# A change to a kernel

A Trainium2 kernel in Tile for eight cores. Each change is traced through the code before it is run; then its result is given, and at the end why.

## The inputs

From the reference program:

~~~python
kernel_name = 'mk_conv_attn_hybrid_d2_conv_nchw256_bb8e4e'
~~~

The reference program's inputs, by name, type and shape, before any split over the cores:

~~~text
x: bfloat16 [8, 256, 64, 64]
L0_conv_W_reduce: bfloat16 [64, 256]
L0_conv_W_proj: bfloat16 [256, 64]
L1_attn_W_qkv: bfloat16 [256, 384]
L1_attn_W_out: bfloat16 [128, 256]
L1_attn_b_out: bfloat16 [256]
L1_ffn_gate_w: bfloat16 [256, 8]
L1_ffn_gate_b: bfloat16 [8]
L1_ffn_w1: bfloat16 [8, 256, 1024]
L1_ffn_b1: bfloat16 [8, 1024]
L1_ffn_w2: bfloat16 [8, 1024, 256]
L1_ffn_b2: bfloat16 [8, 256]
~~~

## The kernel

This version passes the check below. Parts that the changes do not touch are left out, as marked.

~~~python
from contextlib import ExitStack
import numpy as np
import ml_dtypes
from concourse import mybir
import concourse.bass as bass
from concourse.bass_types import dram_disjoint_views
from concourse.libnrt import PhysicalAddress, get_dma_mask_from_physical, logical_to_physical_core_id
F32 = mybir.dt.float32
BF = mybir.dt.bfloat16
I32 = mybir.dt.int32
U32 = mybir.dt.uint32
ACT = mybir.ActivationFunctionType
ALU = mybir.AluOpType
AX = mybir.AxisListType.X
ET = mybir.EngineType
bf16 = ml_dtypes.bfloat16
SEGS = [(0, 4), (4, 8), (12, 8), (20, 8), (28, 4)]
NSEG = len(SEGS)
CH = 256
NSLOT = 1024 + CH
CAPT = 5120.0
def input_shard_spec():
    return {"x": (("core_a", "core_b", "hbm"), None, None, None)}
# ... lines 24 to 41 left out
def _npad():
    rot = (np.arange(4096) + 64) % 4096
    y, x = rot // 64, rot % 64
    ny = np.minimum(y + 3, 63) - np.maximum(y - 3, 0) + 1
    nx = np.minimum(x + 3, 63) - np.maximum(x - 3, 0) + 1
    return (49 - ny * nx).astype(np.float32).reshape(32, 128).T.copy()
def kernel(tc, ins, outs):
    nc = tc.nc
    PE, V, S, G = nc.tensor, nc.vector, nc.scalar, nc.gpsimd
# ... lines 51 to 68 left out
    xd = [nc.dram_tensor(f"xd{s}", (128 * n, 256), BF) for s, (_, n) in enumerate(SEGS)]
    yd = [nc.dram_tensor(f"yd{s}", (128 * n, 256), BF) for s, (_, n) in enumerate(SEGS)]
    S.preload_act_table_set("natural_log_exp_and_others")
    with tc.sbuf_pool(name="const", bufs=1) as cp, tc.sbuf_pool(name="small", bufs=2) as sp:
        PS = {}
        def psf(shape, name):
            t = PS["p"].tile([128, 512], F32, name=name, tag="ps")
            return t
        def psb(name):
            t = PS["p"].tile([128, 1024], BF, name=name, tag="ps")
            return t
        cb = cp.tile([128, 384], BF, name="cb")
        cf = cp.tile([128, 256], F32, name="cf")
# ... lines 82 to 84 left out
        mk = cp.tile([128, 8], F32, name="mk")
        x1t = cp.tile([128, 32, 256], BF, name="x1t")
        w1s = cp.tile([128, 8, 2, 1024], BF, name="w1s")
        w2s = cp.tile([128, 8, 8, 256], BF, name="w2s")
        b1s = cp.tile([128, 64], F32, name="b1s")
        b2s = cp.tile([128, 16], F32, name="b2s")
        bo = cp.tile([128, 256], BF, name="bo")
        bog = cp.tile([128, 8], F32, name="bog")
        sumg = cp.tile([128, 8], F32, name="sumg")
        gb = cp.tile([128, 8], BF, name="gb")
        G1 = cp.tile([128, 32, 8], F32, name="G1")
        LG = cp.tile([128, 32, 8], F32, name="LG")
        oh = cp.tile([128, 32, 8], BF, name="oh")
        prb = cp.tile([128, 32], F32, name="prb")
        posn = cp.tile([128, 32], F32, name="posn")
        scl = cp.tile([128, 32], F32, name="scl")
        rstd1 = cp.tile([128, 32], F32, name="rstd1")
        mv2 = cp.tile([128, 32, 2], F32, name="mv2")
        rstd2 = cp.tile([128, 32], F32, name="rstd2")
        nmr = cp.tile([128, 32], F32, name="nmr")
        eps5 = cp.tile([128, 1], F32, name="eps5")
        V.memset(eps5[:], 1e-5)
        segc = cp.tile([128, NSEG, 8], F32, name="segc")
        slot = cp.tile([128, 32], U32, name="slot")
        ireg = cp.tile([1, NSEG, 20], I32, name="ireg")
        Mb = cp.tile([128, 2, 264], BF, name="Mb")
        flag = cp.tile([1, 8], I32, name="flag")
        ovr = cp.tile([1, 4], I32, name="ovr")
        stf = cp.tile([1, NSEG, 8], F32, name="stf")
        nz = cp.tile([128, 2, 256], BF, name="nz")
        nm = cp.tile([128, 256], mybir.dt.uint16, name="nm")
        with tc.sbuf_pool(name="xp", bufs=1) as xp:
            x1c = xp.tile([128, 2, 4096], BF, name="x1c")
            xn2 = None
            with tc.sbuf_pool(name="ab", bufs=1) as ap, tc.sbuf_pool(name="pt", bufs=9) as ptp, \
                    tc.sbuf_pool(name="w", bufs=2) as wp, tc.psum_pool(name="ps", bufs=8) as pp:
                PS["p"] = pp
                xe = ap.tile([128, 2, 4160], BF, name="xe")
                xh = [x[0, h * 128:(h + 1) * 128].rearrange("c h w -> c (h w)") for h in range(2)]
                wr = ap.tile([64, 256], BF, name="wr")
                wpj = ap.tile([128, 2, 64], BF, name="wpj")
                KA = ap.tile([105, 4096], BF, name="KA")
                QA = ap.tile([105, 4096], BF, name="QA")
                wqkv = ap.tile([128, 2, 384], BF, name="wqkv")
                wout = ap.tile([128, 264], BF, name="wout")
                gw = ap.tile([128, 2, 9], BF, name="gw")
                boc = ap.tile([128, 2], BF, name="boc")
                b1r = ap.tile([64, 128], BF, name="b1r")
                b2r = ap.tile([16, 128], BF, name="b2r")
# ... lines 134 to 154 left out
                wrT = ap.tile([128, 2, 64], BF, name="wrT")
# ... lines 156 to 159 left out
                Vt = ap.tile([128, 32, 65], BF, name="Vt")
                V.memset(Vt[:, :, 64:65], 1.0)
                em = ap.tile([128, 32], F32, name="em")
                pad = ap.tile([128, 32], F32, name="pad")
                G.memset(em[:], 0.0)
                crs = [ap.tile([128, 4, 128], BF, name=f"cr{i}") for i in range(2)]
                for i in range(2):
                    G.memset(crs[i][:], 0.0)
                PT = {}
                PTe = [ap.tile([128, 512], BF, name=f"pte{i}") for i in range(2)]
                kv = ap.tile([128, 32, 257], BF, name="kv")
                G.memset(kv[:, :, 256:257], 1.0)
                rmx = ap.tile([128, 4, 128], BF, name="rmx")
                FN = {}
                def feat(g):
# ... lines 175 to 183 left out
                    sq = wp.tile([128, 8, 64], F32, name="sq")
                    S.activation(out=sq[:], in_=t[:].rearrange("p (i r) -> p i r", i=8), func=ACT.Square)
                    ss = sp.tile([128, 8], F32, name="ss")
                    V.tensor_reduce(out=ss[:], in_=sq[:], axis=AX, op=ALU.add)
                    sc = sp.tile([128, 8], F32, name="sc")
# ... lines 189 to 191 left out
                    fn = ap.tile([128, 8, 65], BF, name=f"fn{g}")
                    mm = sp.tile([128, 8], F32, name="mm")
# ... lines 194 to 198 left out
                def feat_t(g):
# ... lines 200 to 206 left out
                    if g == 0:
                        S.copy(KA[0:64, cs], t[0:64, :])
                    else:
                        nc.sync.dma_start(out=KA[0:64, cs], in_=QA[0:64, cs])
                    V.tensor_tensor(out=pad[0:64, js], in0=em[64:128, js], in1=npad[0:64, js], op=ALU.mult)
                    lo = g * 8
                    if g > 0:
                        V.tensor_tensor(out=pad[64:128, lo - 1:lo + 7], in0=em[0:64, js], in1=npad[64:128, lo - 1:lo + 7], op=ALU.mult)
                    else:
                        V.tensor_tensor(out=pad[64:128, 0:7], in0=em[0:64, 1:8], in1=npad[64:128, 0:7], op=ALU.mult)
                        V.tensor_tensor(out=pad[64:128, 31:32], in0=em[0:64, 0:1], in1=npad[64:128, 31:32], op=ALU.mult)
                def s_chunk(i):
# ... lines 219 to 223 left out
                    p = PTe[i] if i < 2 else ptp.tile([128, 512], BF, name="pt")
# ... lines 225 to 234 left out
                def st_s(c):
                    for i in range(0 if c == 0 else 4 * c + 2, min(32, 4 * c + 6)):
                        s_chunk(i)
                def st_pv(c):
# ... lines 239 to 247 left out
                    den = sp.tile([128, 4], F32, name="den")
# ... lines 249 to 253 left out
                CT = {}
                XQ = {}
                def st_ct(c):
                    t = psb("crT")
                    for a in range(4):
                        PE.transpose(t[:, a * 128:(a + 1) * 128], crs[c % 2][:, a, :], ident)
                    corrT = wp.tile([128, 512], BF, name="corrT")
                    S.copy(corrT[:], t[:, 0:512])
                    CT[c] = corrT
                def st_x1(c):
# ... lines 264 to 272 left out
                    xq = wp.tile([128, 2, 512], BF, name="xsq")
                    G.tensor_tensor(out=xq[:], in0=x1c[:, :, cs], in1=x1c[:, :, cs], op=ALU.mult)
                    XQ[c] = xq
                def st_tm(c):
# ... lines 277 to 292 left out
                    mean = sp.tile([128, 4], F32, name="mean1")
                    var = sp.tile([128, 4], F32, name="var1")
# ... lines 295 to 304 left out
                def st_kv(c):
# ... lines 306 to 316 left out
                    if c == 0:
                        V.tensor_copy(rmx[:], kv[:, js, 0:128])
                    else:
                        V.tensor_tensor(out=rmx[:], in0=rmx[:], in1=kv[:, js, 0:128], op=ALU.max)
                wpT = ap.tile([128, 256], BF, name="wpT")
                wqT = ap.tile([128, 256], BF, name="wqT")
                wkv = ap.tile([128, 2, 256], BF, name="wkv")
                woT = ap.tile([128, 2, 128], BF, name="woT")
                bob = ap.tile([128, 2, 128], BF, name="bob")
                def prep1():
                    G.memset(wpT[64:128, :], 0.0)
                    t = psb("tw")
                    for h in range(2):
                        PE.transpose(t[0:64, h * 128:h * 128 + 128], wpj[:, h, :], ident)
                    V.tensor_copy(wpT[0:64, :], t[0:64, 0:256])
                def prep2():
                    t = psb("tw")
                    PE.transpose(t[:, 0:64], b1r[:], ident[0:64, 0:64])
                    PE.transpose(t[:, 64:80], b2r[:], ident[0:16, 0:16])
                    V.tensor_copy(b1s[:], t[:, 0:64])
                    V.tensor_copy(b2s[:], t[:, 64:80])
                    t = psb("tw")
                    for h in range(2):
                        PE.transpose(t[:, h * 128:h * 128 + 128], wqkv[:, h, 0:128], ident)
                    qm = sp.tile([128, 1], F32, name="qm")
                    V.tensor_reduce(out=qm[:], in_=t[:, 0:256], axis=AX, op=ALU.add)
                    V.tensor_scalar(out=qm[:], in0=qm[:], scalar1=1.0 / 256, scalar2=None, op0=ALU.mult)
                    V.tensor_scalar(out=wqT[:], in0=t[:, 0:256], scalar1=qm[:], scalar2=None, op0=ALU.subtract)
                    t = psf(None, "tw")
                    for h in range(2):
                        PE.matmul(t[:, 0:256], ones, wqkv[:, h, 128:384], start=(h == 0), stop=(h == 1))
                    for h in range(2):
                        V.scalar_tensor_tensor(out=wkv[:, h, :], in0=t[:, 0:256], scalar=-1.0 / 256,
                                               in1=wqkv[:, h, 128:384], op0=ALU.mult, op1=ALU.add)
                    t = psb("tw")
                    for h in range(2):
                        PE.transpose(t[:, h * 128:h * 128 + 128], wout[:, h * 128:(h + 1) * 128], ident)
                    V.tensor_copy(woT[:], t[:, 0:256].rearrange("p (h r) -> p h r", h=2))
                    t = psf(None, "tw")
                    for h in range(2):
                        PE.matmul(t[:, 0:8], woT[:, h, :], gw[:, h, 0:8], start=(h == 0), stop=(h == 1))
                    V.tensor_copy(wout[:, 256:264], t[:, 0:8])
                    t = psf(None, "tw")
                    for h in range(2):
                        PE.matmul(t[:, 0:8], ones, gw[:, h, 0:8], start=(h == 0), stop=(h == 1))
                    V.tensor_copy(sumg[:], t[:, 0:8])
                    t = psf(None, "tw")
                    for h in range(2):
                        V.tensor_scalar(out=bob[:, h, :], in0=ones, scalar1=boc[:, h:h + 1], scalar2=None, op0=ALU.mult)
                    for h in range(2):
                        PE.matmul(t[:, 0:8], bob[:, h, :], gw[:, h, 0:8], start=(h == 0), stop=(h == 1))
                    V.tensor_copy(bog[:], t[:, 0:8])
                feat(0)
                feat(1)
                feat_t(0)
                prep1()
                feat(2)
                feat_t(1)
                st_s(0)
                feat(3)
                feat_t(2)
                feat_t(3)
                for n in range(1, 11):
                    if n - 1 < 8:
                        st_pv(n - 1)
                    if n >= 3:
                        st_kv(n - 3)
                    if n - 1 < 8:
                        st_ct(n - 1)
                    if n < 8:
                        st_s(n)
                    if n - 1 < 8:
                        st_x1(n - 1)
                    if n == 1:
                        prep2()
                    if 0 <= n - 2 < 8:
                        st_tm(n - 2)
                for e in range(8):
                    G.tensor_copy(w1s[0:1, e, 0, 0:1], QA[0:1, 4095:4096])
                    G.tensor_copy(w2s[0:1, e, 0, 0:1], QA[0:1, 4095:4096])
                    nc.sync.dma_start(out=w1s[:, e], in_=ins["L1_ffn_w1"][e].rearrange("(k p) f -> p k f", k=2))
                    nc.sync.dma_start(out=w2s[:, e], in_=ins["L1_ffn_w2"][e].rearrange("(t p) d -> p t d", p=128))
                V.tensor_tensor(out=rmx[:, 0:2], in0=rmx[:, 0:2], in1=rmx[:, 2:4], op=ALU.max)
                V.tensor_tensor(out=rmx[:, 0], in0=rmx[:, 0], in1=rmx[:, 1], op=ALU.max)
                t = psb("rT")
                PE.transpose(t[:, 0:128], rmx[:, 0], ident)
                mx = sp.tile([128, 1], F32, name="mx")
                V.tensor_reduce(out=mx[:], in_=t[:, 0:128], axis=AX, op=ALU.max)
                dg = ap.tile([128, 128], BF, name="dg")
                V.tensor_scalar(out=dg[:], in0=ident, scalar1=mx[:], scalar2=None, op0=ALU.mult)
                t = psf(None, "mb")
                PE.matmul(t[:, 0:128], ones, dg[:], start=True, stop=True)
                mxb = ap.tile([128, 128], BF, name="mxb")
                V.tensor_copy(mxb[:], t[:, 0:128])
                cx = psf(None, "ctx")
                for c in range(8):
                    js = slice(4 * c, 4 * c + 4)
                    ek = ptp.tile([128, 4, 128], BF, name="pt")
                    V.tensor_tensor(out=ek[:], in0=kv[:, js, 0:128], in1=mxb[:].unsqueeze(1).to_broadcast([128, 4, 128]), op=ALU.subtract)
                    S.activation(out=ek[:], in_=ek[:], func=ACT.Exp)
                    for a in range(4):
                        j = 4 * c + a
                        PE.matmul(cx[:, 0:129], ek[:, a, :], kv[:, j, 128:257], start=(j == 0), stop=(j == 31))
                rec = sp.tile([128, 1], F32, name="rec")
                V.reciprocal(out=rec[:], in_=cx[:, 128:129])
                V.tensor_scalar(out=rec[:], in0=rec[:], scalar1=float(32 ** -0.5), scalar2=None, op0=ALU.mult)
                Bm = ap.tile([128, 128], BF, name="Bm")
                V.scalar_tensor_tensor(out=Bm[:], in0=cx[:, 0:128], scalar=rec[:], in1=bmask, op0=ALU.mult, op1=ALU.mult)
                t = psf(None, "t2")
                PE.matmul(t[:, 0:256], Bm[:], wqT[:], start=True, stop=True)
                T2 = ap.tile([128, 256], BF, name="T2")
                V.tensor_copy(T2[:], t[:, 0:256])
                for h in range(2):
                    t = psf(None, "M")
                    PE.matmul(t[:, 0:264], T2[:, h * 128:(h + 1) * 128], wout[:], start=True, stop=True)
                    V.tensor_copy(Mb[:, h, :], t[:, 0:264])
            pin = tc.keep_in_program_order
            with tc.sbuf_pool(name="ff", bufs=1) as fp, tc.sbuf_pool(name="hp", bufs=2) as hp, \
                    tc.sbuf_pool(name="hmp", bufs=4) as hmp, \
                    tc.psum_pool(name="ps2", bufs=3) as pp2, tc.psum_pool(name="psh", bufs=3) as pph, \
                    tc.psum_pool(name="psy", bufs=2) as ppy:
                PS["p"] = pp2
                xTs = [fp.tile([128, 2, NSLOT], BF, name=f"xT{i}") for i in range(2)]
                yTs = [fp.tile([128, 2, NSLOT], BF, name=f"yT{i}") for i in range(2)]
                ys_ = [fp.tile([128, 2, CH], BF, name=f"ys{i}") for i in range(2)]
                def init_pads():
                    for i in range(2):
                        G.memset(ys_[i][:], 0.0)
                        G.memset(xTs[i][:, :, 512:NSLOT], 0.0)
                def b3(a, n):
                    return a.unsqueeze(1).to_broadcast([128, n, 8])
                def b8(a, n):
                    return a.unsqueeze(2).to_broadcast([128, n, 8])
                SM = {}
                def attn(s):
                    j0, TPS = SEGS[s]
                    n8 = TPS * 8
                    js = slice(j0, j0 + TPS)
                    s1 = sp.tile([128, 8], F32, name="s1")[:, 0:TPS]
                    s2 = sp.tile([128, 8], F32, name="s2")[:, 0:TPS]
                    g2 = psf(None, "g2")
                    for i in range(TPS):
                        j = j0 + i
                        xa = [x1c[:, h, 128 * j:128 * j + 128] for h in range(2)]
                        if i % 2 == 0:
                            t = psf(None, "A")
                        tt = t[:, (i % 2) * 256:(i % 2) * 256 + 256]
                        for h in range(2):
                            PE.matmul(tt, xa[h], Mb[:, h, 0:256], start=(h == 0), stop=(h == 1), skip_group_check=True)
                        for h in range(2):
                            PE.matmul(g2[:, i * 8:i * 8 + 8], xa[h], Mb[:, h, 256:264], start=(h == 0), stop=(h == 1), skip_group_check=True)
                        V.scalar_tensor_tensor(out=x1t[:, j, :], in0=tt, scalar=rstd1[:, j:j + 1],
                                               in1=x1t[:, j, :], op0=ALU.mult, op1=ALU.add, accum_out=s1[:, i:i + 1])
                        junk = hp.tile([128, 256], BF, name="junk")
                        S.activation(out=junk[:], in_=x1t[:, j, :], func=ACT.Square, accum_out=s2[:, i:i + 1])
                        yield
                    mean, rs = mv2[:, js, 0], rstd2[:, js]
                    V.tensor_scalar(out=mean, in0=s1[:], scalar1=1.0 / 256, scalar2=None, op0=ALU.mult)
                    msq = sp.tile([128, 8], F32, name="msq")[:, 0:TPS]
                    V.tensor_tensor(out=msq[:], in0=mean, in1=mean, op=ALU.mult)
                    yield
                    V.scalar_tensor_tensor(out=msq[:], in0=s2[:], scalar=1.0 / 256, in1=msq[:], op0=ALU.mult, op1=ALU.subtract)
                    V.tensor_scalar(out=msq[:], in0=msq[:], scalar1=0.0, scalar2=None, op0=ALU.max)
                    yield
                    S.activation(out=rs, in_=msq[:], func=ACT.Ln, bias=eps5[:])
                    S.activation(out=rs, in_=rs, func=ACT.Exp, scale=-0.5)
                    V.scalar_tensor_tensor(out=nmr[:, js], in0=mean, scalar=-1.0, in1=rs, op0=ALU.mult, op1=ALU.mult)
                    L = LG[:, js, :]
                    tmp = sp.tile([128, 8, 8], F32, name="tmp")[:, 0:TPS, :]
                    V.tensor_tensor(out=tmp[:], in0=g2[:, 0:n8].rearrange("p (a b) -> p a b", b=8), in1=b8(rstd1[:, js], TPS), op=ALU.mult)
                    yield
                    V.tensor_tensor(out=L, in0=G1[:, js, :], in1=tmp[:], op=ALU.add)
                    V.tensor_tensor(out=tmp[:], in0=b8(mean, TPS), in1=b3(sumg[:], TPS), op=ALU.mult)
                    yield
                    V.tensor_tensor(out=L, in0=L, in1=tmp[:], op=ALU.subtract)
                    V.tensor_tensor(out=L, in0=L, in1=b8(rs, TPS), op=ALU.mult)
                    yield
                    V.tensor_tensor(out=L, in0=L, in1=b3(gb[:], TPS), op=ALU.add)
                    mxl = sp.tile([128, 8], F32, name="mxl")[:, 0:TPS]
                    mx8 = sp.tile([128, 8], F32, name="mx8")[:, 0:TPS]
                    V.tensor_reduce(out=mxl[:], in_=L, axis=AX, op=ALU.max)
                    yield
                    V.tensor_tensor(out=tmp[:], in0=L, in1=b8(mxl[:], TPS), op=ALU.is_equal)
                    V.tensor_tensor(out=tmp[:], in0=tmp[:], in1=b3(emc, TPS), op=ALU.mult)
                    yield
                    V.tensor_reduce(out=mx8[:], in_=tmp[:], axis=AX, op=ALU.max)
                    o = oh[:, js, :]
                    V.tensor_tensor(out=o, in0=b3(emc, TPS), in1=b8(mx8[:], TPS), op=ALU.is_equal)
                    yield
                    os_ = sp.tile([128, 8], BF, name="os")
                    osf = sp.tile([128, 8], F32, name="osf")
                    V.tensor_reduce(out=osf[:], in_=o.rearrange("p a b -> p b a"), axis=AX, op=ALU.add)
                    yield
                    V.tensor_copy(os_[:], osf[:])
                    t = psf(None, "rk")
                    PE.matmul(t[:, 0:n8], tri, o, start=True, stop=False, skip_group_check=True)
                    for k in range(TPS - 1):
                        m = TPS - 1 - k
                        PE.matmul(t[:, (k + 1) * 8:n8], ones, oh[:, j0 + k, :].unsqueeze(1).to_broadcast([128, m, 8]),
                                  start=False, stop=(k == TPS - 2), skip_group_check=True)
                    t2 = psf(None, "ct")
                    PE.matmul(t2[:, 0:8], ones, os_[:], start=True, stop=True, skip_group_check=True)
                    PE.matmul(t2[:, 9:16], ones, os_[:, 0:1].to_broadcast([128, 7]), start=True, stop=False, skip_group_check=True)
                    for e in range(1, 7):
                        PE.matmul(t2[:, 9 + e:16], ones, os_[:, e:e + 1].to_broadcast([128, 7 - e]),
                                  start=False, stop=(e == 6), skip_group_check=True)
                    st8 = sp.tile([128, 8], F32, name="st8")
                    V.memset(st8[:, 0:1], 0.0)
                    yield
                    V.tensor_copy(st8[:, 1:8], t2[:, 9:16])
                    V.tensor_copy(segc[:, s, :], t2[:, 0:8])
                    yield
                    rk = sp.tile([128, 8, 8], F32, name="rk")[:, 0:TPS, :]
                    V.tensor_tensor(out=rk[:], in0=t[:, 0:n8].rearrange("p (a b) -> p a b", b=8), in1=o, op=ALU.mult)
                    V.tensor_reduce(out=posn[:, js], in_=rk[:], axis=AX, op=ALU.add)
                    yield
                    V.tensor_tensor(out=rk[:], in0=o, in1=b3(st8[:], TPS), op=ALU.mult)
                    sl = sp.tile([128, 8], F32, name="sl")[:, 0:TPS]
                    V.tensor_reduce(out=sl[:], in_=rk[:], axis=AX, op=ALU.add)
                    yield
                    V.tensor_tensor(out=slot[:, js], in0=sl[:], in1=posn[:, js], op=ALU.add)
                    yield
                    scat = []
                    xn2 = hp.tile([128, 8, 256], BF, name="xn2", bufs=3)
                    for i in range(TPS):
                        j = j0 + i
                        if i % 2:
                            S.activation(out=xn2[:, i, :], in_=x1t[:, j, :], func=ACT.Identity, scale=rstd2[:, j:j + 1], bias=nmr[:, j:j + 1])
                        else:
                            V.tensor_scalar(out=xn2[:, i, :], in0=x1t[:, j, :], scalar1=rstd2[:, j:j + 1], scalar2=nmr[:, j:j + 1], op0=ALU.mult, op1=ALU.add)
                        sc_ = nc.gpsimd.indirect_dma_start(
                            out=xd[s][:, :], out_offset=bass.IndirectOffsetOnAxis(ap=slot[:, j:j + 1], axis=0),
                            in_=xn2[:, i, :], in_offset=None)
                        for p_ in scat:
                            tc.declare_no_dep(sc_.ins, p_.ins, reason="slots are distinct")
                        scat.append(sc_)
                        yield
                    x_ = hp.tile([128, 8, 256], BF, name="xs")
                    ld_ = nc.sync.dma_start(out=x_[:, 0:TPS], in_=xd[s][:, :].rearrange("(i p) d -> p i d", p=128))
                    for p_ in scat:
                        tc.add_manual_dep(ld_.ins, p_.ins.name, mybir.DependencyInfo(
                            mybir.DependencyClass.Sync, mybir.DependencyReason.DATA), reason="all slots written")
                    SM[s] = x_
                    DUMP = TPS * 128
                    cn = segc[0:1, s, :]
                    V.tensor_copy(stf[:, s, :], st8[0:1, :])
                    has = sp.tile([1, 8], F32, name="has")
                    q1 = sp.tile([1, 8], F32, name="q1")
# ... lines 565 to 570 left out
                    mxn = sp.tile([1, 1], F32, name="mxn")
# ... lines 572 to 579 left out
                def load(s):
                    x_, xT = SM[s], xTs[s % 2]
                    TPS = SEGS[s][1]
                    for i in range(0, TPS, 4):
                        t = psb("xTp")
                        t4 = t[:].rearrange("p (h i k) -> p h i k", h=2, i=4)
                        for k in range(4):
                            for h in range(2):
                                pin(PE.transpose(t4[:, h, k, :], x_[:, i + k, h * 128:(h + 1) * 128], ident))
                        o = xT[:, :, i * 128:(i + 4) * 128]
                        ii = t[:].rearrange("p (h i) -> p h i", h=2)
                        if (i // 4) % 2:
                            S.copy(o, ii)
                        else:
                            V.tensor_copy(o, ii)
                        yield
# ... lines 596 to 599 left out
                IT = {}
                LAST = {}
                def item_begin(n, s, e):
                    xT = xTs[s % 2]
                    i = n % 4
                    dump = SEGS[s][1] * 128
                    st = nc.values_load(ireg[0:1, s, e:e + 1], engines=[ET.DVE], min_val=0, max_val=dump)
                    for kk, eng, sr in (("p", PE, psr), ("v", V, vsr), ("s", S, ssr)):
                        eng.reg_load(wr_[kk], ireg[0:1, s, 9 + e:10 + e])
                        eng.move_shape([sr[i]], [[(1, wr_[kk])]])
                    xq = hp.tile([128, 2, CH], BF, name="xq")
                    V.tensor_copy(xq[:], xT[:, :, bass.ds(st, CH)])
                    hm = hmp.tile([128, 8, CH], BF, name="hm")
                    bi1, bi2, we = b1s[:, e * 8:e * 8 + 8], b2s[:, e * 2:e * 2 + 2], slice(e, e + 1)
                    IT[n] = dict(s=s, e=e, st=st, xq=xq, hm=hm, b1=bi1, b2=bi2, we=we, a=psr[i], b=vsr[i], c=ssr[i])
                def item_l1(n, f):
                    d = IT[n]
                    t = (d["Hs"] if "Hs" in d else pph.tile([128, CH], F32, name="H", tag="ps"))[:]
# ... lines 618 to 622 left out
                    if f % 2 or f == 4:
                        S.activation(out=d["hm"][:, f, :].shape_from_register(d["c"]), in_=t.shape_from_register(d["c"]), func=ACT.Relu, bias=bi)
                    else:
                        LAST["v"] = V.tensor_scalar(out=d["hm"][:, f, :].shape_from_register(d["b"]), in0=t.shape_from_register(d["b"]),
                                                    scalar1=bi, scalar2=0.0, op0=ALU.add, op1=ALU.max)
                        LAST["bb"] = nc.cur_bb
                def item_l2(n, f):
                    d = IT[n]
                    if f == 0:
                        d["Y"] = d["Ys"] if "Ys" in d else ppy.tile([128, 2, CH], F32, name="Y", tag="ps")
# ... lines 633 to 637 left out
                    if f == 7:
                        yq = ys_[n % 2 if isinstance(n, int) else 0]
                        V.tensor_scalar(out=yq[:, 1, :].shape_from_register(d["b"]), in0=t[:, 1, :].shape_from_register(d["b"]),
                                        scalar1=d["b2"][:, 1:2], scalar2=None, op0=ALU.add)
                        S.activation(out=yq[:, 0, :].shape_from_register(d["c"]), in_=t[:, 0, :].shape_from_register(d["c"]), func=ACT.Identity, bias=d["b2"][:, 0:1])
                        V.tensor_copy(yTs[d["s"] % 2][:, :, bass.ds(d["st"], CH)], yq[:])
                def overflow(s):
                    DUMP = SEGS[s][1] * 128
                    anyo = nc.values_load(ireg[0:1, s, 8:9], engines=[ET.PE, ET.DVE, ET.Activation], min_val=0, max_val=1)
                    with tc.If(anyo != 0):
                        cn, st = segc[0:1, s, :], stf[0:1, s, :]
                        o8 = [sp.tile([1, 8], F32, name=f"o{k}") for k in range(4)]
# ... lines 650 to 657 left out
                        rr = sp.tile([1, 4], F32, name="rr")
                        off = sp.tile([1, 8], F32, name="off")
                        bx = sp.tile([128, 10], F32, name="bx")
                        xq = hp.tile([128, 2, CH], BF, name="xq")
                        hm = hmp.tile([128, 8, CH], BF, name="hm")
                        Hs = pph.tile([128, CH], F32, name="H", tag="ps")
                        Ys = ppy.tile([128, 2, CH], F32, name="Y", tag="ps")
# ... lines 665 to 695 left out
                def ydump(s):
                    yT = yTs[s % 2]
                    TPS = SEGS[s][1]
                    ys = hp.tile([128, 8, 256], BF, name="yr")
                    for i in range(0, TPS, 4):
                        t = psb("yTp")
                        t4 = t[:].rearrange("p (k d) -> p k d", k=4)
                        for k in range(4):
                            for h in range(2):
                                PE.transpose(t4[:, k, h * 128:(h + 1) * 128], yT[:, h, (i + k) * 128:(i + k + 1) * 128], ident)
                        if (i // 4) % 2:
                            S.copy(ys[:, i:i + 4, :], t4)
                        else:
                            V.tensor_copy(ys[:, i:i + 4, :], t4)
                        yield
                    nc.gpsimd.dma_start(out=yd[s][:, :].rearrange("(i p) d -> p i d", p=128), in_=ys[:, 0:TPS])
                    t = psf(None, "fl")
                    for i in range(0, TPS, 2):
                        PE.matmul(t[0:1, :], ones[:, 0:1], ys[:, i:i + 2, :].rearrange("p i d -> p (i d)"), start=(i == 0), stop=(i == TPS - 2))
                    yield
                    fl = sp.tile([1, 2], F32, name="fl")
                    V.tensor_reduce(out=fl[:, 0:1], in_=t[0:1, :], axis=AX, op=ALU.add)
                    V.tensor_tensor(out=fl[:, 1:2], in0=fl[:, 0:1], in1=fl[:, 0:1], op=ALU.subtract)
                    V.tensor_scalar(out=flag[:, s:s + 1], in0=fl[:, 1:2], scalar1=0.0, scalar2=None, op0=ALU.is_equal)
                    yield
                YG = {}
                def gather(s, c):
                    yg = hp.tile([128, 4, 256], BF, name="yg", bufs=3)
                    for a in range(4):
                        j = SEGS[s][0] + 4 * c + a
                        nc.gpsimd.indirect_dma_start(
                            out=yg[:, a, :], out_offset=None, in_=yd[s][:, :],
                            in_offset=bass.IndirectOffsetOnAxis(ap=slot[:, j:j + 1], axis=0))
                    YG[s, c] = yg
                    yield
                def combine(s, c):
                    yg = YG[s, c]
                    q = SEGS[s][0] // 4 + c
                    lds, (ok,) = nc.values_load_multi_w_load_instructions(flag[0:1, s:s + 1], engines=[ET.DVE], min_val=0, max_val=1)
                    if LAST.get("bb") is nc.cur_bb:
                        for i in lds:
                            tc.add_manual_dep(i.ins, LAST["v"].ins.name, mybir.DependencyInfo(
                                mybir.DependencyClass.NoSync, mybir.DependencyReason.DATA), reason="behind this step")
                    with tc.If(ok == 0):
                        for a in range(4):
                            y, sa = yg[:, a, :], scl[:, 4 * q + a:4 * q + a + 1]
                            V.tensor_scalar(out=nz[:, 0], in0=y, scalar1=sa, scalar2=None, op0=ALU.mult)
                            V.tensor_scalar(out=nz[:, 1], in0=nz[:, 0], scalar1=1e4, scalar2=-1e4, op0=ALU.min, op1=ALU.max)
                            V.memset(y, 0.0)
                            V.tensor_tensor(out=nm[:], in0=nz[:, 0], in1=nz[:, 0], op=ALU.is_equal)
                            V.copy_predicated(y, nm[:], nz[:, 1])
                            V.tensor_tensor(out=nz[:, 1], in0=nz[:, 0], in1=nz[:, 0], op=ALU.subtract)
                            V.tensor_scalar(out=nm[:], in0=nz[:, 1], scalar1=0.0, scalar2=None, op0=ALU.is_equal)
                            V.copy_predicated(y, nm[:], nz[:, 0])
                            V.memset(sa, 1.0)
                    oc = hp.tile([128, 1024], BF, name="oc")
                    t = psb("oTp")
                    t4 = t[:].rearrange("p (h k c) -> p h k c", h=2, k=4)
                    for a in range(4):
                        j = 4 * q + a
                        pin(V.scalar_tensor_tensor(out=yg[:, a, :], in0=yg[:, a, :], scalar=scl[:, j:j + 1],
                                                   in1=x1t[:, j, :], op0=ALU.mult, op1=ALU.add))
                        for h in range(2):
                            pin(PE.transpose(t4[:, h, a, :], yg[:, a, h * 128:(h + 1) * 128], ident))
                        yield
                    S.copy(oc[:], t[:])
                    ship(q, oc)
                    yield
                def out_cols(q, o, i):
                    if q < 7:
                        return [(o[..., 64 + 512 * q:576 + 512 * q], i)]
                    return [(o[..., 3648:4096], i[..., 0:448]), (o[..., 0:64], i[..., 448:512])]
                def recv(q, total):
                    cc.wait_inc(sems[q], total, acquire=[xi[q][:, :, :]])
                    for h in range(2):
                        o = out[1:8, h * 128:(h + 1) * 128].rearrange("r c h w -> r c (h w)")
                        for oo, ii in out_cols(q, o, xi[q][:, :, h * 512:(h + 1) * 512]):
                            nc.sync.dma_start(out=oo, in_=ii)
                def ship(q, oc, got=None):
                    for arm in tc.SwitchCoreId([ET.Pool, ET.SP]):
                        r = arm.logical % 8
                        node = arm.node_id_4
                        phys = [logical_to_physical_core_id(arm.logical - r + k, node) for k in range(8)]
                        if r == 0:
                            total = sum(bin(get_dma_mask_from_physical(p, phys[0])).count("1") for p in phys[1:])
                            if got is not None:
                                recv(got, total)
                            if oc is not None:
                                for h in range(2):
                                    o = out[0, h * 128:(h + 1) * 128].rearrange("c h w -> c (h w)")
                                    for oo, ii in out_cols(q, o, oc[:, h * 512:(h + 1) * 512]):
                                        nc.sync.dma_start(out=oo, in_=ii)
                        elif oc is not None:
                            dst = PhysicalAddress.from_phys(phys[0], node_id=node)
                            cc.remote_dma(xi[q][r - 1], oc[:], remote_sem=sems[q], pid=dst.pnc, routing_id=dst.rid,
                                          dma_engine_mask=get_dma_mask_from_physical(phys[r], phys[0]))
                def cap_send():
                    tot = sp.tile([128, 8], F32, name="tot")
                    V.tensor_copy(tot[:], segc[:, 0, :])
                    for s in range(1, NSEG):
                        V.tensor_tensor(out=tot[:], in0=tot[:], in1=segc[:, s, :], op=ALU.add)
                    inc = cc.remote_dma_broadcast_einops(ev[:], tot[:], remote_sem=sems[8], repeat="R p f -> S p R f")
                    cc.wait_inc(sems[8], inc, acquire=[ev[:]])
                    yield
                def cap_apply():
                    t = psf(None, "cnt")
                    PE.matmul(t[:, 0:8], ones[64:128, :], oh[64:128, 31, :], start=True, stop=True)
                    r0 = sp.tile([128, 8], F32, name="r0")
                    V.tensor_copy(r0[:], t[:, 0:8])
                    me = sp.tile([128, 8, 8], F32, name="me")
                    V.tensor_tensor(out=me[:], in0=ev[:], in1=mk[:].unsqueeze(2).to_broadcast([128, 8, 8]), op=ALU.mult)
                    for d in (4, 2, 1):
                        V.tensor_tensor(out=me[:, 0:d, :], in0=me[:, 0:d, :], in1=me[:, d:2 * d, :], op=ALU.add)
                    kp = sp.tile([128, 32], F32, name="kp")
                    run = sp.tile([128, 8], F32, name="run")
                    V.tensor_tensor(out=run[:], in0=me[:, 0, :], in1=r0[:], op=ALU.add)
                    for s in range(NSEG):
                        j0, TPS = SEGS[s]
                        js = slice(j0, j0 + TPS)
                        tmp = sp.tile([128, 8, 8], F32, name="tmp")[:, 0:TPS, :]
                        V.tensor_tensor(out=tmp[:], in0=oh[:, js, :], in1=b3(run[:], TPS), op=ALU.mult)
                        if s == NSEG - 1:
                            adj = sp.tile([128, 8], F32, name="adj")
                            V.tensor_tensor(out=adj[64:128, :], in0=me[64:128, 0, :], in1=segc[64:128, s, :], op=ALU.subtract)
                            V.tensor_tensor(out=adj[64:128, :], in0=adj[64:128, :], in1=r0[64:128, :], op=ALU.add)
                            V.tensor_tensor(out=tmp[64:128, TPS - 1, :], in0=oh[64:128, 31, :], in1=adj[64:128, :], op=ALU.mult)
                        yield
                        V.tensor_reduce(out=kp[:, js], in_=tmp[:], axis=AX, op=ALU.add)
                        V.tensor_tensor(out=run[:], in0=run[:], in1=segc[:, s, :], op=ALU.add)
                    V.tensor_tensor(out=kp[:], in0=kp[:], in1=posn[:], op=ALU.add)
                    V.tensor_scalar(out=kp[:], in0=kp[:], scalar1=CAPT - 0.5, scalar2=None, op0=ALU.is_lt)
                    V.tensor_tensor(out=scl[:], in0=kp[:], in1=prb[:], op=ALU.mult)
                ev = cp.tile([128, 8, 8], F32, name="evc")
                xi = [nc.dram_tensor(f"xi{q}", (7, 128, 1024), BF) for q in range(8)]
                stack = ExitStack()
                cc = stack.enter_context(tc.collective(
                    replica_groups=[list(range(8))], shared_outs=[ev[:]] + [t[:, :, :] for t in xi], sems=9))
                sems = cc.sems
                def run(g):
                    for _ in g:
                        pass
                run(attn(0))
                init_pads()
                run(attn(1))
                run(load(0))
                items = [(s, e) for s in range(NSEG) for e in range(8)]
                first = {}
                for n, (s, e) in enumerate(items):
                    first.setdefault(s, n)
                LAG = 2
                st_of = lambda s, e: (first[s] + e - 1) * 8
                def land(q):
                    ship(None, None, q)
                    yield
                lane_a = [(0, attn(2)), (st_of(1, 1), attn(3)), (0, attn(4)), (0, cap_send())]
                lane_b = [(36, load(1))]
                for s in range(NSEG - 1):
                    lane_b += [(st_of(s + 1, 1) + LAG + 4, ydump(s)), (0, gather(s, 0))]
                    if s == 1:
                        lane_b += [(st_of(2, 3), cap_apply()), (0, combine(0, 0)), (st_of(2, 6), land(0))]
                    if SEGS[s][1] > 4:
                        lane_b.append((0, gather(s, 1)))
                    if s + 2 < NSEG:
                        lane_b.append((st_of(s + 1, 4), load(s + 2)))
                    if s > 0:
                        q = SEGS[s][0] // 4
                        if s > 1:
                            lane_b.append((st_of(s + 1, 5), land(q - 1)))
                        lane_b.append((st_of(s + 1, 6) + 4, combine(s, 0)))
                        if s < 3:
                            lane_b.append((st_of(s + 1, 8) + 4, land(q)))
                            lane_b.append((st_of(s + 2, 1) + 2, combine(s, 1)))
                        else:
                            lane_b.append((st_of(s + 1, 8), combine(s, 1)))
                lanes = [lane_a, lane_b]
                def step(now, force=None):
                    for bg in lanes:
                        while bg:
                            t0, g = bg[0]
                            if t0 > now and force is None:
                                break
                            if force is not None and not any(g_ is force for _, g_ in bg):
                                break
                            try:
                                next(g)
                                if force is None:
                                    break
                            except StopIteration:
                                bg.pop(0)
                                if g is force:
                                    break
                need = {}
                for t0, g in lane_b:
                    if g.__name__ == "load":
                        need[len(need) + 1] = g
                overflow(0)
                item_begin(0, *items[0])
                for f in range(8):
                    item_l1(0, f)
                total = len(items) * 8
                for k in range(total + LAG):
                    i1 = k + 8
                    if i1 < total:
                        n, f = divmod(i1, 8)
                        if f == 0:
                            s, e = items[n]
                            if e == 0 and any(g is need[s] for _, g in lane_b):
                                step(k, need[s])
                            if e == 0:
                                overflow(s)
                            item_begin(n, s, e)
                        item_l1(n, f)
                    i2 = k - LAG
                    if i2 >= 0:
                        item_l2(*divmod(i2, 8))
                    step(k)
                while any(lanes):
                    step(10 ** 9)
                run(ydump(NSEG - 1))
                run(gather(NSEG - 1, 0))
                ship(None, None, 5)
                ship(None, None, 6)
                run(combine(NSEG - 1, 0))
                ship(None, None, 7)
                stack.close()
~~~

## The check

Each version is built for the chip and then run in the instruction-level simulator with its race detector on. The run must end, and the outputs must be finite and agree with the reference within bounds. A version can fail by a data race, a semaphore race, a deadlock, NaN or inf, wrong values, a read of memory that it has not written, or a refusal by the build. The simulator fills memory that was never written with NaN and refuses most reads of bytes that still belong to an earlier tile. Tile gives a tile its slot at its first write; tiles of one tag take their slots in the order in which the code first writes them, while other ready work may be reordered; a deadlock over slots is found when the kernel is built.

## Change 1, to the kernel above

~~~diff
--- before.py
+++ after.py
@@ -433,8 +433,8 @@
             pin = tc.keep_in_program_order
             with tc.sbuf_pool(name="ff", bufs=1) as fp, tc.sbuf_pool(name="hp", bufs=2) as hp, \
                     tc.sbuf_pool(name="hmp", bufs=4) as hmp, \
-                    tc.psum_pool(name="ps2", bufs=3) as pp2, tc.psum_pool(name="psh", bufs=3) as pph, \
-                    tc.psum_pool(name="psy", bufs=2) as ppy:
+                    tc.psum_pool(name="ps2", bufs=3) as pp2, tc.psum_pool(name="psh", bufs=4) as pph, \
+                    tc.psum_pool(name="psy", bufs=1) as ppy:
                 PS["p"] = pp2
                 xTs = [fp.tile([128, 2, NSLOT], BF, name=f"xT{i}") for i in range(2)]
                 yTs = [fp.tile([128, 2, NSLOT], BF, name=f"yT{i}") for i in range(2)]
~~~

### Trace

1. The diff has one hunk, in the `with` that opens `ps2`, `psh` and `psy`. Pool `psh` (`pph`) goes from `bufs=3` to `bufs=4`; pool `psy` (`ppy`) goes from `bufs=2` to `bufs=1`. Pool `ps2` stays at 3. The tiles touched are `H` (`[128, CH]` F32, tag `ps`) in `item_l1` and `overflow`, and `Y` (`[128, 2, CH]` F32, tag `ps`) in `item_l2` and `overflow`. No semaphore, index or shape changes.

2. PSUM space. `H` is 256 × 4 = 1024 bytes, padded to one bank. `Y` is 2 × 256 × 4 = 2048 bytes, exactly one bank. `ps2` tiles are `[128, 512]` F32 or `[128, 1024]` BF, 2048 bytes each. The sum is 3 + 4 + 1 = 8 banks; before it was 3 + 3 + 2 = 8. The PSUM page of the Trainium skill gives 8 banks of 2 KiB per partition, so the space fits. The earlier pool `ps` of 8 closes with its `with` block before this one opens.

3. `H` with four slots. `item_l1(n, f)` takes a fresh `H` per f, fills it, and drains it by `S.activation` or `V.tensor_scalar` into `d["hm"][:, f, :]`. More slots only loosen the wait of a new `H` on an older drain. First trips: f = 0..3 take slots 0..3, and f = 4 waits for the drain of f = 0. That drain depends on the matmuls of f = 0 and on an `hm` slot, nothing later. No cycle arises here.

4. `Y` with one slot, in the steady loop. `item_l2(n, 0)` creates `d["Y"]`; f = 7 reads it through `t[:, 1, :]` on V and `t[:, 0, :]` on S. Item 0 has i2 = 0..7 at k = 2..9; item 1's f = 0 comes at k = 10. By k = 9 the code has written both readers of item 0's `Y`. So the release of the first `Y` depends only on instructions written before the second `Y`'s first write. Middle trip: item 20 runs at k = 162..169 and item 21 at 170. Last: item 39 runs at k = 314..321, and total + LAG = 322 ends the loop. At most one normal `Y` is open in code order.

5. Question: can the drain of item n be queued behind something that needs item n+1's `Y`? At k = 9 the order is `item_l1(2, 1)`, since i1 = 17, then `item_l2(0, 7)`, then `step`. At k = 10 it is `item_l1(2, 2)`, then `item_l2(1, 0)`. The drain into `ys_[n % 2]` needs the copy of item n−2 to have read `yq`, which is older. PE waits at item n+1's first matmul for the V and S drains; those wait on item n's last matmul, already ahead on PE. V and S work ahead of the drains is older and needs only earlier results. The chain points backwards; the change costs time, not progress.

6. Question: does `overflow(s)` open its own `Ys` while a normal `Y` is live? That is the sharp case for one slot. `overflow(s)` runs when f == 0 and e == 0, at k = 8·first[s] − 8. For s = 1, first = 8 and k = 56: `item_begin(8)` is preceded by `overflow(1)`, while i2 = 54 has not yet been written. The last second-layer step was k = 55, i2 = 53, which is divmod (6, 5). So item 6's `Y` was allocated and written at f = 0..5, and its readers at f = 7 are written at k = 57, after the overflow block.

7. In `overflow`, `Ys = ppy.tile([128, 2, CH], F32, name="Y", tag="ps")` has the same tag, within `with tc.If(anyo != 0)`. Its use is through `d["Ys"]` in `item_l2`, by `d["Y"] = d["Ys"] if "Ys" in d`; `isinstance(n, int) else 0` shows that a non-integer key is used there. The dictionary and calls stand in lines left out (665 to 695), yet nothing else uses `Ys`. The first write of `Ys` thus comes in code order after item 6's `Y` first write and before item 6's last reads.

8. With two slots, item 6's `Y` holds one and `Ys` takes the other. With one, `Ys` must wait for the f = 7 drain of item 6. The `If` is scheduled as a discrete unit, whose inside cannot interleave with outside instructions.

9. Can item 6's f = 6 and f = 7 be moved ahead of the block? Their matmuls depend only on `hm` of item 6, written at k = 46 and 47, so data would allow those. But the drains at f = 7 also write `ys_[0]`, since 6 % 2 = 0, and `item_l2` inside the `If` uses the same `ys_[0]` for its non-integer key; the drains are traced after the `If`, so they must follow it. The slot waits for a release behind the block, and the block precedes it: a cycle at build, whatever `anyo` is at run time.

10. `overflow(0)` at the start has no open `Y`, so it closes. At s = 2, first = 16, k = 120, i2 last 117 = (14, 5): the same shape recurs. The `H` side inside `overflow` gains a slot and is safe.

11. Weighing: space fits and the steady loop drains backwards, but `overflow(1)` needs a second `Y` slot while item 6 holds the only one. The build is forecast to find a deadlock over the `psy` slot. The remaining doubt lies in the left-out lines of `overflow`.

Verdict before the run: it deadlocks (chance of passing: 6 in 100).

### Result

The version deadlocked.

~~~text
concourse.bass_interp.DeadlockException: Deadlock detected!
Tile Y_2659 (needed by I-2636, BassTileConditionalBlock from kernel.py::647) is waiting for a slot of tag 'ps' of pool 'psy' (bufs=1); all of that tag's slots are held by Y_2591.
If the tiles on a line above must be live at the same time, raise bufs= for their tag or give some of them another tag.
Core 0, ins I-2976, InstTensorLoad from kernel.py::608 deadlocked waiting for instruction I-2908, InstTensorLoad from kernel.py::684 to start in instruction I-2976
Core 0, ins I-2976, InstTensorLoad from kernel.py::608 deadlocked waiting for instruction I-2911, InstMoveShape from kernel.py::685 to start in instruction I-2976
Core 0, ins I-2979, InstMoveShape from kernel.py::609 deadlocked waiting for instruction I-2976, InstTensorLoad from kernel.py::608 to start in instruction I-2979
Core 0, ins I-2980, InstTensorLoad from kernel.py::608 deadlocked waiting for instruction I-2915, InstMoveShape from kernel.py::685 to start in instruction I-2980
Core 0, ins I-2980, InstTensorLoad from kernel.py::608 deadlocked waiting for instruction I-2912, InstTensorLoad from kernel.py::684 to start in instruction I-2980
Core 0, ins I-2983, InstMoveShape from kernel.py::609 deadlocked waiting for instruction I-2980, InstTensorLoad from kernel.py::608 to start in instruction I-2983
Core 0, ins I-2989, InstTensorCopy from kernel.py::611 deadlocked waiting for in
~~~

## Trying a fix

Steps 6 to 9 found it: Y_2659, needed by conditional block I-2636 (line 647), is `Ys` of `overflow(1)`; Y_2591, sole holder of `psy` (bufs=1), is item 6's `Y`. `Ys` needs another slot; `psh` has four, and its readers precede the block.

~~~diff
--- before.py
+++ after.py
@@ -662,5 +662,5 @@
                         hm = hmp.tile([128, 8, CH], BF, name="hm")
                         Hs = pph.tile([128, CH], F32, name="H", tag="ps")
-                        Ys = ppy.tile([128, 2, CH], F32, name="Y", tag="ps")
+                        Ys = pph.tile([128, 2, CH], F32, name="Y", tag="ps")
                         for r in range(DUMP // CH - 1):
                             V.tensor_scalar(out=ind, in0=pre, scalar1=r + 0.5, scalar2=None, op0=ALU.is_lt)
~~~

`item_l1` writes each `H` and its drain in one call, so no `H` is open when `overflow` starts; `Hs` and `Ys` take two of four slots. `Ys` fills exactly one 2 KiB bank, to which `H` is padded anyway, so the total stays 4 + 1 + 3 = 8 banks. Normal `Y` tiles never overlap in code order. The small risk is an unseen use in lines 665 to 695. Chance of passing: 92 in 100.

The patched version passed the check.

The run confirms that `psh=4` with `psy=1` builds once `Ys` leaves `psy`, and that no use in the left-out lines 665 to 695 keeps it from building or from passing this check; it was not run on a chip. Whether the check's inputs ever enter the `If` is not printed. It does not show why item 6's readers stayed behind the block. The patch cures the fault and keeps both counts. Inside the block `Ys` takes one `psh` slot beside the one that `Hs` already took; no other printed place takes a `psy` tile inside an `If`.

## Why change 1 failed

An `If` block is placed as one unit, so every slot that it needs and that a tile from outside holds must become free through instructions that can run before it. That follows from how Tile schedules an `If`; here the readers at f = 7 come after the block in code order and write `ys_[0]`, which the block uses too, so they cannot run before it.

Before the change, the second slot of `psy` protected these lines: the half-used `Y` kept one, and the block could take the other. The steady loop alone never needed it.

On a chip. The build stops while the instructions are being ordered, so no program exists and nothing reaches a chip.

The trace in hindsight. Steps 6 to 9 decided it. Recounted for them: 8·8 − 8 = 56, 55 − 2 = 53 = (6, 5), f = 7 at k = 57, and for s = 2, k = 120 with 117 = (14, 5).

Step 7 rested partly on left-out lines, for where `Ys` is first written; step 9 leaned on the use of `ys_[0]` inside the block, which comes through the same left-out lines. The message settles the first, since the conditional block needs the new `Y`. For the second it shows that the other `Y` still holds the slot when the block asks, though not why its readers were not moved ahead. The pass of the patched version, in which only the pool of `Ys` differs, bears out steps 3 to 5 for the steady loop and step 2's bank sum, 3 + 4 + 1 = 8. In its first trips step 3 left out `Hs` of `overflow(0)`, which is written before item 0's first `H` and takes a `psh` slot first; that wait also points backwards, so the step's conclusion stands.

To carry over. When a pool's `bufs` is lowered, look for another allocation of the same pool and tag inside an `If` block and count which tiles are still unread, in code order, where that block stands.
